# A change to a kernel

A Trainium2 kernel in raw Bass. Each change is traced through the code before it is run; then its result is given, and at the end why.

## The inputs

The reference program's inputs, by name, type and shape:

~~~text
L0_attn_x: float32 [32, 512, 256]
L0_attn_Wq: float32 [256, 256]
L0_attn_bq: float32 [256]
L0_attn_Wk: float32 [256, 256]
L0_attn_bk: float32 [256]
L0_attn_Wv: float32 [256, 256]
L0_attn_bv: float32 [256]
L0_attn_Wp: float32 [256, 256]
L0_attn_bp: float32 [256]
L0_attn_Wo: float32 [256, 256]
L0_attn_bo: float32 [256]
L0_attn_u: float32 [1, 16, 1, 16]
L0_attn_v: float32 [1, 16, 1, 16]
L0_ffn_gate_w: float32 [256, 8]
L0_ffn_w1: float32 [8, 256, 1024]
L0_ffn_w2: float32 [8, 1024, 256]
~~~

## The kernel

This version passes the check below. Parts that the changes do not touch are left out, as marked.

~~~python
from contextlib import ExitStack
import numpy as np
import concourse.bass as bass
from concourse import mybir
ALU = mybir.AluOpType
ACT = mybir.ActivationFunctionType
F32 = mybir.dt.float32
F32R = mybir.dt.float32r
BF16 = mybir.dt.bfloat16
U32 = mybir.dt.uint32
AX_X = mybir.AxisListType.X
P = 128
D = 256
DC = D // P
B = 32
S = 512
TT = S // P
H = 16
HD = D // H
NQ = 4
QH = H // NQ
GH = 2
ROWS = P // GH
COPIES = ROWS // HD
MH = P // HD
NE = 8
F = 1024
FC = F // P
CAP = 2 * S // NE
HALF = B // 2
GB = 4
# ... lines 32 to 37 stand in the diff
        return
    eng.wait_ge(sem, value)
def wait_alone(eng, sem, value):
    wait(eng, sem, value)
    if not isinstance(value, int):
        eng.nop(nofuse=True)
def first_apart(eng, n, body):
    body(0)
    with eng.Fori(1, n) as i:
        body(i)
def ends_apart(eng, n, body):
    body(0)
    with eng.Fori(1, n - 1) as i:
        body(i)
    body(n - 1)
class Shared:
    def __init__(self, nc, ctx):
        def sb(name, words, dt=F32):
            return ctx.enter_context(nc.sbuf_tensor(name, [P, words], dt))
        self.ident = sb("ident", P)
        self.picks = sb("picks", B * NE, U32)
        self.chosen = sb("chosen", B * NE)
        self.gathered = sb("gathered", 2 * GB * D)
        self.ring = sb("ring", 4 * TT * (S + 1))
# ... lines 62 to 75 left out
    return pool.indirect_dma_start(xg[:, g % 2, k], None, xn_d, bass.IndirectOffsetOnAxis(ap=picks[:, g * GB + k, e:e + 1], axis=0))
class Memory:
    def __init__(self, nc, ctx, phase):
        self.nc, self.ctx, self.phase = nc, ctx, phase
    def sb(self, name, shape, dt=F32):
        return self.ctx.enter_context(self.nc.sbuf_tensor(f"{self.phase}_{name}", shape, dt))
    def ps(self, name, shape):
        return self.ctx.enter_context(self.nc.psum_tensor(f"{self.phase}_{name}", shape, F32))
    def sem(self, name):
        return self.ctx.enter_context(self.nc.semaphore(f"{self.phase}_{name}"))
def shape_constants():
    pos = np.arange(S, dtype=np.float32)
    idx = np.arange(D // 2, dtype=np.float32)
    inv = (np.float32(1.0) / np.float32(10000.0) ** (np.float32(2.0) * idx / np.float32(D))).astype(np.float32)
    ang = (pos[:, None] * inv[None, :]).astype(np.float32)
    sinusoid = np.ascontiguousarray(np.concatenate([np.sin(ang), np.cos(ang)], axis=-1).astype(np.float32).T)
    ident = np.eye(P, dtype=np.float32)
# ... lines 93 to 103 stand in the diff
    NS = 4
    PACK = P // 4
    EARLY = 3
    LEAD = 5
    LAG = 2
    NX = 8
    NW = 4
    BH = 2 * H
    QUADS = 2 * NQ
    GROUPS = BH // GH
    NG8 = H // GH
    TILES = BH // MH
    QUERIES, KEYS = 0, 1
    ITERS = B // 2
    with ExitStack() as ctx:
        m = Memory(nc, ctx, "att")
# ... lines 120 to 126 stand in the diff
        wqkv = m.sb("wqkv", [P, 2, 3, DC, D], F32R)
        pos = m.sb("pos", [P, NG8, S], F32R)
        shifted = m.sb("shifted", [P, NX, TT, S])
        wst = shifted[:, 1].rearrange("p t s -> p (t s)").rearrange("p (k c n) -> p k c n", k=4, c=DC)
        sinus = shifted[:, 0].rearrange("p t s -> p (t s)")[:, 0:DC * S].rearrange("p (c s) -> p c s", c=DC)
        flat = shifted[:, :, :, :].rearrange("p k t s -> p (k t s)")
        xin, xn, xts = (flat[:, k * NS * TT * D:(k + 1) * NS * TT * D] for k in range(1, 4))
        xin = xin.rearrange("p (n t d) -> p n t d", n=NS, t=TT)
        xn = xn.rearrange("p (n t d) -> p n t d", n=NS, t=TT)
        xts = xts.rearrange("p (n c s) -> p n c s", n=NS, c=DC)
        xt = m.sb("xt", [P, 2, 2, DC, S], F32R)
# ... lines 138 to 144 stand in the diff
        val = m.sb("val", [P, 2, TT, H, HD + 1])
        xo = shared.ring[:, :].rearrange("p (k t c) -> p k t c", k=NW, t=TT)
        mn = m.sb("mn", [P, NX, TT])
        pt = m.sb("pt", [P, TT, S])
        osb = m.sb("osb", [P, 2, QH, P])
        rows = shared.gathered[:, DC * S:(DC + 2) * S].rearrange("p (h s) -> p h s", h=2)
        best = m.sb("best", [P, 2, CAP])
        first_row = m.sb("first_row", [P, 2])
        scores_t = pt[:, 0:2]
        probs = pt[:, 2:4].rearrange("p h (t r) -> p h t r", t=TT)
        small = osb[:, :, :, :].rearrange("p k h t -> p (k h t)")
        top, den, inv = (small[:, k * P:(k + 1) * P] for k in range(3))
        gw = small[:, 3 * P:3 * P + DC * (2 * PACK - NE)].rearrange("p (c n) -> p c n", c=DC)
        stats = small[:, 4 * P:4 * P + NS * TT * 6].rearrange("p (n t k) -> p n t k", n=NS, t=TT)
        mv = small[:, 5 * P:5 * P + NS * TT * 2].rearrange("p (n t k) -> p n t k", n=NS, t=TT)
        sd = small[:, 6 * P:6 * P + NS * TT].rearrange("p (n t) -> p n t", n=NS)
        rstd = small[:, 6 * P + NS * TT:6 * P + 2 * NS * TT].rearrange("p (n t) -> p n t", n=NS)
# ... lines 162 to 170 left out
        qn_k = qn[:, 1]
        op = m.ps("op", [P, S])
        mp = m.ps("mp", [P, S])
        bias_k, bias_p = vectors[:, 1], vectors[:, 2]
# ... lines 175 to 193 left out
        row = m.sem("row")
# ... lines 195 to 203 left out
        p_high = m.sem("p_high")
        p_low = m.sem("p_low")
        p_spread = m.sem("p_spread")
# ... lines 207 to 217 left out
        qv_high = m.sem("qv_high")
        qv_low = m.sem("qv_low")
        qu_high = m.sem("qu_high")
        qu_low = m.sem("qu_low")
        k_high = m.sem("k_high")
        k_low = m.sem("k_low")
        v_full = m.sem("v_full")
        v_ready = m.sem("v_ready")
        qv_full = m.sem("qv_full")
        qv_out = m.sem("qv_out")
        qu_full = m.sem("qu_full")
        qu_out = m.sem("qu_out")
        kd_full = m.sem("kd_full")
# ... lines 231 to 244 left out
        def even_group(kk, last):
            g = kk // GH + 1
            return g if kk % GH == 0 and not (last and g >= GROUPS) else None
        def odd_group(kk, last):
            g = (kk + 7) // GH
            return g if kk % GH == 1 and not (last and g >= GROUPS) else None
        def query_tile(kk, last):
            t = (kk + 3) // MH + 1
            return t if kk % MH == 5 and not (last and t >= TILES) else None
        def key_tile(kk, last):
            t = (kk - 3) // MH + 1
            return t if kk % MH == 3 and not (last and t >= TILES) else None
        def values_at(kk, last):
            half = {9: 0, H - 1: 1}.get(kk % H)
            return (kk // H + 1, half) if half is not None and not (last and kk // H + 1 >= 2) else None
# ... lines 260 to 266 left out
        def of_head(kk):
            j = kk % GH
            return slice(j * ROWS, (j + 1) * ROWS)
        with nc.Block() as block:
            @block.sync
            def _(sp):
# ... lines 273 to 290 left out
                sp.dma_start(spread[:, :, :, :].bitcast(F32), spread_d).then_inc(const_in, 16)
# ... lines 292 to 302 left out
                    if b:
                        store_xt(b - 1)
                    if b == 8:
                        sp.wait_ge(xt_stored[0], 16)
                        load_xt(0)
                store_xt(B - 1)
                def write_x(i, kk):
                    slot, turn = of_slot(kk)
                    wait_alone(sp, x_out, (i * BH + kk + 1) * 2)
                    wait_alone(sp, x_shifted[slot], (i * (BH // NX) + turn) * 16)
                    sp.dma_start(xs_d[slot].rearrange("(p t c) -> p t c", t=TT, c=S + 1), xo[:, kk % NW]).then_inc(x_written[slot], 16)
                def store_o(i, q):
                    wait_alone(sp, o_out, i * QUADS + q + 1)
                    at = bass.ds(i * 2 + q // NQ, 1)
                    dst = att_d[at].rearrange("o (q h v) t -> (o q) v h t", q=NQ, h=QH)
                    for t in range(TT):
                        sp.dma_start(dst[q % NQ, :, :, t * P:(t + 1) * P], osb[32 * t:32 * t + HD, q % 2]).then_inc(o_stored[q % 2], 16)
                    for t in range(TT):
# ... lines 321 to 327 stand in the diff
                load_xt(1)
                def body(i):
                    first = isinstance(i, int) and i == 0
                    last = isinstance(i, int) and i == ITERS - 1
                    for kk in range(BH):
                        if not (last and kk + LEAD - 1 >= BH):
                            write_x(i, kk + LEAD - 1)
                        if kk % H == 4 and not last:
                            load_xt(i * 2 + 2 + kk // H)
                        if kk % QH == 0 and not (first and kk < 2 * QH):
                            store_o(i, kk // QH - 2)
                        if last and kk == BH - 2:
                            for k in range(NX):
                                sp.wait_ge(x_written[k], B * H // NX * 16)
                            load_first(sp, w1, 0, w1s).then_inc(shared.w1_in, 16)
                            load_second(sp, w2, 0, w2s).then_inc(shared.w2_in, 16)
                ends_apart(sp, ITERS, body)
                store_o(ITERS - 1, QUADS - 2)
                store_o(ITERS - 1, QUADS - 1)
                for k in range(2):
                    sp.wait_ge(o_stored[k], B * NQ // 2 * 2 * TT * 16)
            @block.gpsimd
            def _(pool):
                pool.memset(val[:, :, :, :, :], 0.0).then_inc(ones_set, 1)
                wait_alone(pool, ones_set, 1)
                pool.memset(val[:, :, :, :, HD:HD + 1], 1.0).then_inc(ones_set, 1)
                pool.memset(xo[:, :, :, 0:1], 0.0).then_inc(edge_set, 1)
                def in_order(tile):
                    return tile.rearrange("p (q t) -> p t q", t=TT)
                def by_tile(tile):
                    return tile.rearrange("p (t q) -> p t q", t=TT)
# ... lines 359 to 367 stand in the diff
                    split_queries(v, 1, qv_full, qv_high, qv_low)
                def with_u(i, t):
                    v = i * TILES + t
                    wait_alone(pool, q_kept, v * 2 + 2)
                    split_queries(v, 0, qu_full, qu_high, qu_low)
# ... lines 373 to 382 stand in the diff
                    wait_alone(pool, k_full, (b - 1) * (H // MH))
                    wait_alone(pool, v_full, (b - 1) * 2)
                    pool.tensor_copy(xt[:, s, 0], xf[:, :, :]).then_inc(xt_high, 1)
                    wait_alone(pool, xt_high, b + 1)
                    pool.tensor_tensor(xt[:, s, 1], xf[:, :, :], xt[:, s, 0].bitcast(F32), ALU.subtract).then_inc(xt_low, 1)
                def read_x(i, kk):
                    slot, turn = of_slot(kk)
                    wait_alone(pool, x_written[slot], (i * (BH // NX) + turn + 1) * 16)
                    wait_alone(pool, t_full, (i * BH + kk - NX + 1) * TT)
                    pool.dma_start(shifted[:, slot], xs_d[slot][S:S + S * S].rearrange("(p t c) -> p t c", t=TT, c=S)).then_inc(x_shifted[slot], 16)
                split_xt(0, 0)
                pool.wait_ge(p_out_dve, NG8 // 2)
                pool.wait_ge(p_out_act, NG8 // 2)
# ... lines 396 to 402 stand in the diff
                    pool.wait_ge(xn_stored[n], 16 * (B // NS))
                    pool.wait_ge(xt_stored[n], 16 * (B // NS))
                read_x(0, 1)
                read_x(0, 2)
                with_v(0, 1)
                split_xt(1, 1)
                def body(i):
                    last = isinstance(i, int) and i == ITERS - 1
                    for kk in range(BH):
                        t = kk // MH + 1
                        if not (last and kk + LEAD - 2 >= BH):
                            read_x(i, kk + LEAD - 2)
                        if kk % MH == 4 and not (last and t >= TILES):
                            keys(i, t)
                        if kk % MH == 5 and not (last and t >= TILES):
                            with_u(i, t)
                        if kk % MH == 6 and t % 2 and not last:
                            split_xt(i * 2 + 2 + t // 2, t // 2)
                        if kk % MH == MH - 1 and not (last and t + 1 >= TILES):
# ... lines 422 to 425 left out
                for n in range(NS):
                    pool.wait_ge(xn_stored[n], 16 * (B // NS))
                by_batch = picks[:, :].rearrange("p (b e) -> p b e", e=NE)
                for g in range(2):
                    for k in range(GB):
                        gather_tokens(pool, xn_d, by_batch, xg, 0, g, k).then_inc(shared.x_in[g], 16)
            @block.scalar
            def _(act):
                act.wait_ge(eps_set, 1)
                def find_root(b):
                    act.wait_ge(aggr, (b + 1) * TT)
                    act.activation(sd[:, b % NS], mv[:, b % NS, :, 1], ACT.Sqrt, bias=eps).then_inc(root, 1)
                def copy_turned(b):
                    act.wait_ge(turned, b + 1)
                    wait(act, xt_stored[b % NS], b // NS * 16)
                    wait(act, scored, b - NS + 1)
                    act.activation(xts[:, b % NS].rearrange("p c (q t) -> p c q t", t=TT),
# ... lines 443 to 454 stand in the diff
                def keep_keys(i, t):
# ... lines 456 to 461 stand in the diff
                    if b:
                        copy_turned(b - 1)
                    if b == 3:
                        act.wait_ge(const_in, 16 * CONST_LOADS)
                    if b in (3, 4):
                        keep_positions(b - 3)
                    if b == 5:
                        act.activation(wqkv[:, 0], wst[:, 0:3], ACT.Copy).then_inc(w_high, 1)
                    if 6 <= b < 6 + NG8 // 2:
                        g = 2 * (b - 6) + 1
                        act.wait_ge(p_spread, g + 1)
                        act.activation(pos[:, g], op[:, :], ACT.Copy).then_inc(p_out_act, 1)
                    if b == 22:
                        act.wait_ge(biased, 2)
                        keep_queries(0, 0)
                    if b == 25:
                        keep_keys(0, 0)
                copy_turned(B - 1)
                def x_evacuate(i, kk, half):
                    if half == 0 and not (isinstance(i, int) and i * BH + kk < NW):
                        slot, turn = of_slot(kk - NW)
                        act.wait_ge(x_written[slot], (i * (BH // NX) + turn + 1) * 16)
                    act.wait_ge(x_full, (i * BH + kk) * 2 + half + 1)
                    act.activation(xo[:, kk % NW, 2 * half:2 * half + 2, 1:S + 1], xp[:, :, :], ACT.Copy).then_inc(x_out, 1)
                def exponential(i, kk, t):
                    act.wait_ge(added, (i * BH + kk) * TT + t + 1)
                    act.activation(shifted[:, kk % NX, t], shifted[:, kk % NX, t], ACT.Exp, bias=mn[:, kk % NX, t:t + 1],
                                   scale=-1.0).then_inc(exp_done, 1)
                def t_evacuate(i, kk):
                    n = i * BH + kk
                    act.wait_ge(t_full, (n + 1) * TT)
                    wait(act, o_full, n)
                    act.activation(pt[:, TT - 1], tp[:, 1], ACT.Copy).then_inc(t_out_act, 1)
                def o_evacuate(i, q):
                    u = i * QUADS + q
                    act.wait_ge(o_full, (u + 1) * QH)
                    wait(act, o_stored[q % 2], (u - q % 2) * (TT * 16))
# ... lines 499 to 512 left out
                def body(i):
                    first = isinstance(i, int) and i == 0
                    last = isinstance(i, int) and i == ITERS - 1
                    for kk in range(BH):
# ... lines 517 to 535 left out
                        if kk % QH == 2 and not (first and kk < QH):
                            o_evacuate(i, kk // QH - 1)
# ... lines 538 to 544 left out
            def _(dve):
                dve.memset(eps, EPS).then_inc(eps_set, 1)
                dve.memset(gw, 0.0).then_inc(padded, 1)
                def statistics(b):
                    dve.wait_ge(x_in[b % NS], (b // NS + 1) * 16)
                    for t in range(TT):
                        dve.bn_stats(stats[:, b % NS, t], xin[:, b % NS, t]).then_inc(stat, 1)
                    dve.wait_ge(stat, (b + 1) * TT)
                    for t in range(TT):
                        dve.bn_aggr(mv[:, b % NS, t], stats[:, b % NS, t]).then_inc(aggr, 1)
                def normalise(b):
                    k = b % NS
                    dve.wait_ge(root, b + 1)
                    dve.reciprocal(rstd[:, k], sd[:, k]).then_inc(recip, 1)
                    dve.wait_ge(recip, b + 1)
                    wait(dve, xn_stored[k], b // NS * 16)
                    wait(dve, turned, b - NS + 1)
                    for t in range(TT):
# ... lines 563 to 570 stand in the diff
                    dve.wait_ge(qv_full, v + 1)
                    wait(dve, x_full, (v - 1) * GH * 2)
                    dve.tensor_copy(qv[:, g % 2], mp[:, :]).then_inc(qv_out, 1)
                def qu_evacuate(i, g):
                    v = i * GROUPS + g
                    dve.wait_ge(qu_full, v + 1)
                    wait(dve, s_full, (v - 1) * GH * TT)
                    dve.tensor_copy(qu[:, g % 2], mp[:, :]).then_inc(qu_out, 1)
                def kd_evacuate(i, g):
                    v = i * GROUPS + g
                    dve.wait_ge(kd_full, v + 1)
                    wait(dve, s_full, (v - 1) * GH * TT)
                    dve.tensor_copy(kd[:, g % 2], mp[:, :]).then_inc(kd_out, 1)
                def stage_v(i, bb, half):
                    b = i * 2 + bb
                    dve.wait_ge(v_full, b * 2 + half + 1)
                    wait(dve, o_full, (b - 1) * H)
                    dve.tensor_tensor(val[:, bb % 2, 2 * half:2 * half + 2, :, 0:HD],
                                      mp[:, :].rearrange("p (t h v) -> p t h v", t=2, h=H),
                                      bv[:, :].rearrange("p (h v) -> p h v", h=H).unsqueeze(1).to_broadcast([P, 2, H, HD]),
                                      ALU.add).then_inc(v_ready, 1)
                def add(i, kk, t):
# ... lines 593 to 597 left out
                    dve.tensor_tensor_reduce(out=shifted[:, kk % NX, t], in0=sp_[:, t % 2], in1=shifted[:, kk % NX, t], scale=-0.25,
                                             scalar=-NEG, op0=ALU.add, op1=ALU.min,
                                             accum_out=mn[:, kk % NX, t:t + 1]).then_inc(added, 1)
                def t_evacuate(i, kk, t):
                    n = i * BH + kk
                    dve.wait_ge(t_full, n * TT + t + 1)
                    if t == 0:
                        wait(dve, o_full, n)
                    dve.tensor_copy(pt[:, t], tp[:, t % 2]).then_inc(t_out_dve, 1)
                def pick(n):
                    k, j = divmod(n, 6)
                    h, eight = j % 2, slice(8 * k, 8 * k + 8)
                    wait(dve, taken[h], 3 * k + j // 2)
                    if j < 2:
                        dve.max(best[:, h, eight], rows[:, h]).then_inc(taken[h], 1)
                    elif j < 4:
                        dve.max_index(where[:, h, eight], best[:, h, eight], rows[:, h]).then_inc(taken[h], 1)
                    else:
                        dve.match_replace(rows[:, h], best[:, h, eight], rows[:, h], -1.0).then_inc(taken[h], 1)
                def list_tokens():
# ... lines 618 to 620 left out
                    for h in range(2):
                        dve.wait_ge(listed, h + 1)
                        dve.tensor_scalar(token[:, h], token[:, h], first_row[:, h:h + 1], None, ALU.add).then_inc(listed, 1)
                def keep_lists():
                    dve.wait_ge(back, 1)
                    dve.tensor_copy(picks[:, :], mp[:, 0:2 * P]).then_inc(picked, 1)
                    dve.tensor_copy(chosen[:, :], mp[:, 2 * P:4 * P]).then_inc(picked, 1)
                statistics(0)
                for b in range(B):
# ... lines 630 to 632 left out
                    if b == 2:
                        dve.wait_ge(const_in, 16 * CONST_LOADS)
                        for k in range(2):
                            dve.tensor_tensor(bias_q[:, k], vectors[:, 0], vectors[:, 3 + k], ALU.add).then_inc(biased, 1)
                    if b in (4, 5):
                        position_lows(b - 4)
                    if b == 6:
                        dve.wait_ge(w_high, 1)
                        dve.tensor_tensor(wqkv[:, 1], wst[:, 0:3], wqkv[:, 0].bitcast(F32), ALU.subtract).then_inc(w_low, 1)
                    if 7 <= b < 7 + NG8 // 2:
                        g = 2 * (b - 7)
                        dve.wait_ge(p_spread, g + 1)
                        dve.tensor_copy(pos[:, g], mp[:, :]).then_inc(p_out_dve, 1)
# ... lines 646 to 661 left out
                dve.tensor_tensor(p3, g3, top.unsqueeze(2).to_broadcast(over_experts), ALU.subtract).then_inc(step, 1)
                qu_evacuate(0, 0)
                dve.wait_ge(exped, 1)
                dve.tensor_reduce(den, p3, AX_X, ALU.add).then_inc(step, 1)
# ... lines 666 to 669 left out
                add(0, 0, 0)
                dve.wait_ge(by_expert, 1)
                dve.tensor_copy(rows[:, :, :], tp[:, :, :]).then_inc(row, 1)
                dve.wait_ge(row, 1)
                def body(i):
                    first = isinstance(i, int) and i == 0
                    last = isinstance(i, int) and i == ITERS - 1
                    for kk in range(BH):
# ... lines 678 to 680 left out
                        add(i, kk, 1)
                        add(i, kk, 2)
# ... lines 683 to 689 left out
                        add(i, kk, 3)
                        if not (last and kk == BH - 1):
                            add(i, kk + 1, 0)
# ... lines 693 to 714 left out
            def _(pe):
                def turn_batch(b):
                    pe.wait_ge(normed, b + 1)
                    wait(pe, copied, b - 1)
                    for c in range(DC):
                        for t in range(TT):
                            ins = pe.transpose(quad[:, b % 2, c, t * P:(t + 1) * P], xn[:, b % NS, t, c * P:(c + 1) * P], ident[:, :])
                    ins.then_inc(turned, 1)
                def score(b):
                    pe.wait_ge(copied, b + 1)
                    group, v = b // 4, b % 4
                    of_group = slice(group % 4 * PACK, (group % 4 + 1) * PACK)
                    for c in range(DC):
                        ins = pe.matmul(tp[of_group, group // 4, :], gw[:, c, PACK - NE - v * NE:2 * PACK - NE - v * NE],
                                        xts[:, b % NS, c, :], start=(v == 0 and c == 0), stop=(v == 3 and c == DC - 1))
                    ins.then_inc(scored, 1)
                def project_positions(c):
# ... lines 732 to 748 stand in the diff
                        for c in range(DC):
                            ins = pe.matmul(mp[:, :], wqkv[:, wi, k, c, t % DC * P:(t % DC + 1) * P], xt[:, s, xi, c, :],
                                            start=(n == 0 and c == 0), stop=(n == 2 and c == DC - 1))
                    ins.then_inc(sem, 1)
                def project_q(i, t):
                    pe.wait_ge(xt_low, i * 2 + t // DC + 1)
                    project(0, t, q_full)
                def project_k(i, t):
                    project(1, t, k_full)
                def project_v(i, bb, half):
                    s = bb % 2
                    for t in range(2):
                        tok = (2 * half + t) * P
                        for n, (wi, xi) in enumerate(SPLITS):
                            for c in range(DC):
                                ins = pe.matmul(mp[:, t * D:(t + 1) * D], xt[:, s, xi, c, tok:tok + P], wqkv[:, wi, 2, c, :],
                                                start=(n == 0 and c == 0), stop=(n == 2 and c == DC - 1))
# ... lines 766 to 784 stand in the diff
                        pe.wait_ge(q_kept, (i * TILES + query_tile(kk, last) + 1) * 2)
                    elif kk % MH == 3 and key_tile(kk, last) is not None:
                        pe.wait_ge(k_kept, i * TILES + key_tile(kk, last) + 1)
                    elif values_at(kk, last):
                        pe.wait_ge(v_ready, v_done)
                    elif lists_at(i, kk):
                        pe.wait_ge(picked, 2)
                    elif odd_group(kk, last) is not None:
                        pe.wait_ge(qv_out, i * GROUPS + odd_group(kk, last) + 1)
                def position(i, kk, t):
                    n = i * BH + kk
                    if t == 0:
                        pe.wait_ge(qv_out, i * GROUPS + kk // GH + 1)
                    if t % 2 == 0:
                        wait(pe, x_out, n * 2 + t // 2)
                    rows = of_head(kk)
                    ins = pe.matmul(xp[:, t % 2, :], qv[rows, kk // GH % 2, t * P:(t + 1) * P], pos[rows, kk // GH % NG8, :], start=True, stop=True)
                    if t % 2:
                        ins.then_inc(x_full, 1)
                def content(i, kk, t):
                    n = i * BH + kk
                    if t == 0:
                        pe.wait_ge(qu_out, i * GROUPS + kk // GH + 1)
                        pe.wait_ge(kd_out, i * GROUPS + kk // GH + 1)
                    wait(pe, added, n * TT + t - 1)
                    rows = of_head(kk)
                    pe.matmul(sp_[:, t % 2, :], qu[rows, kk // GH % 2, t * P:(t + 1) * P], kd[rows, kk // GH % 2, :],
                              start=True, stop=True).then_inc(s_full, 1)
                def scores(i, kk, half, last):
                    for t in (2 * half, 2 * half + 1):
# ... lines 815 to 819 left out
                def turn(i, kk, c):
                    n = i * BH + kk
                    pe.wait_ge(exp_done, (n + 1) * TT)
                    if c == 1:
                        wait(pe, t_out_act, n)
                    else:
                        wait(pe, t_out_dve, n * (TT - 1) + max(c - 1, 0))
# ... lines 827 to 829 left out
                def times_values(i, kk):
                    n = i * BH + kk
                    pe.wait_ge(v_ready, (i * 2 + kk // H + 1) * 2)
                    if kk % QH == 0:
                        wait(pe, o_out, i * QUADS + kk // QH)
                    for c in range(TT):
                        if c < TT - 1:
                            pe.wait_ge(t_out_dve, n * (TT - 1) + c + 1)
                        else:
                            pe.wait_ge(t_out_act, n + 1)
                        for t in range(TT):
                            ins = pe.matmul(op[32 * t:32 * t + HD + 1, kk % QH * P:(kk % QH + 1) * P], val[:, kk // H % 2, c, kk % H, :],
                                            pt[:, c, t * P:(t + 1) * P], start=(c == 0), stop=(c == TT - 1))
                    ins.then_inc(o_full, 1)
                pe.wait_ge(gate_in, 32)
                for b in range(B):
                    turn_batch(b)
                    if b:
                        score(b - 1)
                    if b == 2:
                        pe.wait_ge(const_in, 16 * CONST_LOADS)
# ... lines 851 to 857 stand in the diff
                        pe.wait_ge(w_low, 1)
                        pe.wait_ge(xt_low, 1)
                        pe.wait_ge(p_out_dve, NG8 // 2)
                        project_v(0, 0, 0)
                    if b == 17:
                        pe.wait_ge(v_ready, 1)
                        project_v(0, 0, 1)
                    if b == 20:
                        pe.wait_ge(v_ready, 2)
                        project_q(0, 0)
                    if b == 23:
                        pe.wait_ge(q_kept, 2)
                        project_k(0, 0)
                    if b == 26:
                        pe.wait_ge(k_kept, 1)
                        spread_qv(0, 0)
                    if b == 29:
                        pe.wait_ge(qv_out, 1)
# ... lines 876 to 909 left out
                pe.wait_ge(row, 1)
                def body(i):
                    first = isinstance(i, int) and i == 0
                    last = isinstance(i, int) and i == ITERS - 1
                    for kk in range(BH):
# ... lines 915 to 947 left out
                        if lists_at(i, kk):
                            pe.wait_ge(listed, 4)
                            for h in range(2):
                                pe.transpose(mp[:, h * P:(h + 1) * P], token[:, h], ident[:, :])
                                ins = pe.transpose(mp[:, (2 + h) * P:(3 + h) * P], best[:, h], ident[:, :])
# ... lines 953 to 964 left out
def ffn_phase(nc, x, Wo, bo, w1, w2, xn_d, shared, ffn_d, att_d, sums_d, inv_d, mid_d, out):
    MIX = 1
    with ExitStack() as ctx:
# ... lines 968 to 978 left out
        w1p = m.sb("w1p", [P, 2, DC, F], F32R)
        w2p = m.sb("w2p", [P, 2, FC, D], F32R)
        xp = m.sb("xp", [P, 2, 2, DC, GB * CAP], F32R)
        hp = m.sb("hp", [P, 2, 2, FC, S], F32R)
        sums = m.sb("sums", [P, B * H * S // P])
        wo = m.sb("wo", [P, DC, D])
        bob = m.sb("bob", [P, D])
        heads = m.sb("heads", [P, 2 * 2, DC, S])
        tokens = m.sb("tokens", [P, 2 * 2, TT, D])
        yb = m.sb("yb", [P, 2, TT, D], BF16)
# ... lines 989 to 1041 left out
        with nc.Block() as block:
            @block.sync
            def _(sp):
# ... lines 1045 to 1052 left out
                for g in range(NG):
                    rows = ffn_d[g * GB * S:(g + 1) * GB * S].rearrange("(p k r) d -> p k (r d)", p=P, r=TT)
                    sp.dma_start(rows, zero.unsqueeze(1).to_broadcast([P, GB * S // P // TT, TT * D])).then_inc(zeroed[g], 16)
# ... lines 1056 to 1061 left out
                def load_mid(b, s):
                    wait_alone(sp, a_full, b - 1)
                    sp.dma_start(att[:, s], att_d[bass.ds(b, 1)].rearrange("o (c p) t -> p (o c) t", p=P)).then_inc(m_in[s], 16)
                    for c in range(DC):
                        of_c = inv_d[bass.ds(b, 1), c * (H // DC):(c + 1) * (H // DC)]
                        sp.dma_start(inv[:, s, c], of_c.rearrange("o h t -> (o h) t").unsqueeze(1).to_broadcast([H // DC, HD, S])
# ... lines 1068 to 1073 left out
                def load_mids(g):
# ... lines 1075 to 1077 left out
                    wait(sp, stored[g % 2], g // 2 * GB * 16)
                    for k in range(GB):
                        sp.dma_start(result(g, k), mid_d[g * GB + k].rearrange("(p t) d -> p t d", p=P)).then_inc(t_in[g % 2], 16)
                def load_sums(g):
                    sp.wait_ge(y_stored[g % 2], ((NE - 1) * NG // 2 + g // 2 + 1) * GB * 16)
                    for k in range(GB):
                        b = g * GB + k
                        wait(sp, rounded, (g - 1) * GB + k + 1)
# ... lines 1086 to 1119 left out
            def _(pool):
# ... lines 1121 to 1125 left out
                def scatter(t):
# ... lines 1127 to 1129 left out
                    for k in range(GB):
                        wait_alone(pool, y_out, t * GB + k + 1)
                        pool.indirect_dma_start(ffn_d, bass.IndirectOffsetOnAxis(ap=picks[:, g * GB + k, e:e + 1], axis=0),
                                                ys[:, g % 2, k], None, compute_op=ALU.add).then_inc(y_stored[g % 2], 16)
                def prepare(b):
                    pool.wait_ge(m_in[b % 2], (b // 2 + 1) * 64)
                    pool.tensor_tensor(att[:, b % 2], att[:, b % 2], inv[:, b % 2], ALU.mult).then_inc(divided, 1)
                    pool.tensor_tensor(xi[:, b % 2], xi[:, b % 2], bob[:, :].unsqueeze(1).to_broadcast([P, TT, D]), ALU.add).then_inc(biased, 1)
# ... lines 1138 to 1151 left out
            def _(act):
                def split_w1(e, f):
                    wait(act, up_full, (e * NG - 1) * FC + f + 1)
                    act.wait_ge(w1_in, (e + 1) * 16)
                    cols = slice(f * P, (f + 1) * P)
                    act.activation(w1p[:, 0, :, cols], w1s[:, :, cols], ACT.Copy).then_inc(w1_high, 1)
                def split_w2(e, half):
                    wait(act, (y_half, y_full)[half], e * NG * GB)
                    act.wait_ge(w2_in, (e + 1) * 16)
                    rows = slice(half * FC // 2, (half + 1) * FC // 2)
                    act.activation(w2p[:, 0, rows], w2s[:, rows, :], ACT.Copy).then_inc(w2_high, 1)
                def split_x(e, g):
                    t = e * NG + g
                    act.wait_ge(x_turned, t + 1)
                    wait(act, up_full, (t - 1) * FC)
                    act.activation(xp[:, g % 2, 0], tx[:, :, :], ACT.Copy).then_inc(x_high, 1)
                def round_sum(g, k):
                    b = g * GB + k
                    act.wait_ge(r_in[k], (g + 1) * 16)
                    wait(act, summed, b - 1)
                    act.activation(yb[:, k % 2], ysum[:, k], ACT.Copy).then_inc(rounded, 1)
                def body(e, mixing=False):
                    last = isinstance(e, int) and e == NE - 1
                    for g in range(NG):
                        t = e * NG + g
                        for f in range(FC):
                            act.wait_ge(up_full, t * FC + f + 1)
                            if f == 0:
                                wait(act, y_full, (t - 1) * GB)
                            act.activation(hp[:, g % 2, 0, f], up[:, f % 4], ACT.Gelu_apprx_tanh).then_inc(h_high, 1)
                            wait(act, h_low, t * FC + f - 1)
# ... lines 1183 to 1199 left out
            def _(dve):
                def split_x(e, g):
                    t = e * NG + g
                    dve.wait_ge(x_high, t + 1)
                    dve.tensor_tensor(xp[:, g % 2, 1], tx[:, :, :], xp[:, g % 2, 0].bitcast(F32), ALU.subtract).then_inc(x_low, 1)
                def y_evacuate(e, g, k):
                    t = e * NG + g
                    dve.wait_ge(y_full, t * GB + k + 1)
                    if k == 0:
                        wait(dve, y_stored[g % 2], (e * (NG // 2) + g // 2) * (GB * 16))
                    prob = probs[:, g % NG * GB + k, bass.ds(e + g // NG, 1)]
                    dve.tensor_scalar(ys[:, g % 2, k], yp[:, k % 2, 0:D], prob, None, ALU.mult).then_inc(y_out, 1)
                def split_w1(e, f):
                    dve.wait_ge(w1_high, e * FC + f + 1)
                    cols = slice(f * P, (f + 1) * P)
                    dve.tensor_tensor(w1p[:, 1, :, cols], w1s[:, :, cols], w1p[:, 0, :, cols].bitcast(F32), ALU.subtract).then_inc(w1_low, 1)
                def split_w2(e, half):
                    dve.wait_ge(w2_high, e * 2 + half + 1)
                    rows = slice(half * FC // 2, (half + 1) * FC // 2)
                    dve.tensor_tensor(w2p[:, 1, rows], w2s[:, rows, :], w2p[:, 0, rows].bitcast(F32), ALU.subtract).then_inc(w2_low, 1)
                def mid_evacuate(b, s):
                    dve.wait_ge(biased, b + 1)
                    dve.wait_ge(a_full, b + 1)
                    wait(dve, m_stored[s], (b // 2) * 16 if isinstance(b, int) else (b - s) * 8)
                    dve.tensor_tensor(mid[:, s], ap, xi[:, s], ALU.add).then_inc(m_out, 1)
                def add_sum(g, k):
# ... lines 1226 to 1228 left out
                    dve.tensor_tensor(result(g, k), result(g, k), yb[:, k % 2], ALU.add).then_inc(summed, 1)
                def body(e, mixing=False):
                    first = isinstance(e, int) and e == 0
                    last = isinstance(e, int) and e == NE - 1
                    for g in range(NG):
                        t = e * NG + g
                        for f in range(FC):
                            dve.wait_ge(h_full, t * FC + f + 1)
                            dve.tensor_tensor(hp[:, g % 2, 1, f], hf[:, f % 2], hp[:, g % 2, 0, f].bitcast(F32),
                                              ALU.subtract).then_inc(h_low, 1)
# ... lines 1239 to 1263 left out
            def _(pe):
                def down(e, g, k, half):
                    t = e * NG + g
                    if half == 0:
                        if k == 0:
                            pe.wait_ge(h_low, (t + 1) * FC)
                        wait(pe, y_out, t * GB + k - 1)
                    if k == 0:
                        pe.wait_ge(w2_low, e * 2 + half + (1 if g >= 0 else -1))
                    for f in range(4 * half, 4 * half + 4):
# ... lines 1274 to 1276 left out
                    ins.then_inc((y_half, y_full)[half], 1)
# ... lines 1278 to 1284 left out
                def turn(e, g, after_mix=None):
                    t = e * NG + g
                    pe.wait_ge(x_in[g % 2], (e * (NG // 2) + g // 2 + 1) * (GB * 16))
                    wait(pe, x_low, t)
                    if after_mix is not None:
                        wait(pe, m_out, after_mix + 1)
# ... lines 1291 to 1294 left out
                def body(e, mixing=False):
# ... lines 1296 to 1299 left out
                    for g in range(NG):
                        t = e * NG + g
                        pe.wait_ge(x_low, t + 1)
                        for f in range(FC):
                            if g == 0:
                                pe.wait_ge(w1_low, e * FC + f + 1)
                            wait(pe, h_full, t * FC + f - 3)
# ... lines 1307 to 1322 left out
def build(nc, x, Wq, bq, Wk, bk, Wv, bv, Wp, bp, Wo, bo, u, v, gate_w, w1, w2, out):
    names = ("sinusoid", "ident", "first_row", "spread")
# ... lines 1325 to 1327 left out
    ffn_d = nc.dram_tensor("ffn_d", [B * S, D], F32).ap()
# ... lines 1329 to 1335 left out
    with ExitStack() as ctx:
        shared = Shared(nc, ctx)
        attention_phase(nc, x, gate_w, weights, w1, w2, (c["sinusoid"], c["ident"], c["first_row"], c["spread"]), xn_d, xt_d, xs_d,
# ... lines 1339 to 1343 left out
def kernel(**inputs):
# ... lines 1345 to 1350 left out
    for name in _INS:
        a = _np.ascontiguousarray(inputs[name])
        arrays[f"in_{name}_dram"] = a
        args.append(nc.dram_tensor(f"in_{name}_dram", a.shape, _mybir.dt.from_np(a.dtype), kind="ExternalInput").ap())
    for i, (shape, dtype) in enumerate(_OUTS):
        dt = _mybir.dt.from_np(_np.dtype(dtype))
        args.append(nc.dram_tensor(f"out_{i}_dram", shape, dt, kind="ExternalOutput").ap())
# ... lines 1358 to 1361 left out
~~~

## The check

Each version is built for the chip and then run in the instruction-level simulator with its race detector on. The run must end, and the outputs must be finite and agree with the reference within bounds. A version can fail by a data race, a semaphore race, a deadlock, NaN or inf, wrong values, a read of memory that it has not written, or a refusal by the build. The simulator fills memory that was never written with NaN and refuses most reads of bytes that still belong to an earlier tile.

## Change 1, to the kernel above

~~~diff
--- before.py
+++ after.py
@@ -32,6 +32,8 @@
 NG = B // GB
 EPS = 1e-5
 NEG = -3.0e38
+FORMER = slice(0, P // 2)
+LATER = slice(P // 2, P)
 SPLITS = ((0, 0), (0, 1), (1, 0))
 def wait(eng, sem, value):
     if isinstance(value, int) and value <= 0:
@@ -93,11 +95,12 @@
     first_row = (np.arange(2)[None, :] * HALF + np.arange(P)[:, None] // NE).astype(np.float32) * np.float32(S)
     picks_high = ((1, 1, 0, 0), (1, 0, 1, 0))
     spread = np.zeros((P, 2, 2, P), np.float32)
-    for head in range(MH):
+    for head in range(QH):
         for kind in range(2):
             for copy in range(COPIES):
-                row = head % GH * ROWS + copy * HD
-                spread[head * HD:(head + 1) * HD, kind, 1 - picks_high[kind][copy], row:row + HD] = np.eye(HD)
+                column = head % GH * ROWS + copy * HD
+                row = head * HD if picks_high[kind][copy] else P // 2 + head * HD
+                spread[row:row + HD, kind, head // GH, column:column + HD] = np.eye(HD)
     return sinusoid, ident, first_row, spread
 def attention_phase(nc, x, gate_w, w, w1, w2, consts, xn_d, xt_d, xs_d, att_d, sums_d, shared):
     sin_d, ident_d, first_row_d, spread_d = consts
@@ -120,7 +123,7 @@
         ident, picks, chosen = shared.ident, shared.picks, shared.chosen
         w1s, w2s = shared.weights()
         xg = shared.tokens()
-        spread = m.sb("spread", [P, 2, 2, P], F32R)
+        spread = m.sb("spread", [P, 2, QH // GH, P], F32R)
         vectors = m.sb("vectors", [P, 5, DC])
         bias_q = m.sb("bias_q", [P, 2, DC])
         bv = m.sb("bv", [P, D])
@@ -138,7 +141,7 @@
         xf = shared.gathered[:, 0:DC * S].rearrange("p (c s) -> p c s", c=DC)
         qn = m.sb("qn", [P, 2, S])
         qc = m.sb("qc", [P, 2, 2, S], F32R)
-        kc = m.sb("kc", [P, 2, 2, S], F32R)
+        kc = m.sb("kc", [P, 2, S], F32R)
         qu = m.sb("qu", [P, 2, S], F32R)
         qv = m.sb("qv", [P, 2, S], F32R)
         kd = m.sb("kd", [P, 2, S], F32R)
@@ -321,7 +324,7 @@
                         row = 32 * t + HD
                         sp.dma_start(sums_d[at].rearrange("o (q h) t -> (o q) h t", q=NQ)[q % NQ:q % NQ + 1, :, t * P:(t + 1) * P],
                                      osb[row:row + 1, q % 2]).then_inc(o_stored[q % 2], 16)
-                sp.wait_ge(p_low, DC)
+                sp.wait_ge(p_low, DC * 2)
                 sp.wait_ge(w_low, 1)
                 for k in range(LEAD - 1):
                     write_x(0, k)
@@ -359,9 +362,15 @@
                 def split_queries(v, k, spread_full, high, low):
                     wait_alone(pool, spread_full, v * (MH // GH))
                     pool.tensor_copy(by_tile(qc[:, k, 0]), in_order(qn[:, k])).then_inc(high, 1)
-                    wait_alone(pool, high, v + 1)
-                    pool.tensor_tensor(by_tile(qc[:, k, 1]), in_order(qn[:, k]), by_tile(qc[:, k, 0].bitcast(F32)),
+                    wait_alone(pool, high, v * 3 + 1)
+                    pool.tensor_tensor(by_tile(qc[LATER, k, 1]), in_order(qn[LATER, k]), by_tile(qc[LATER, k, 0].bitcast(F32)),
+                                       ALU.subtract).then_inc(high, 1)
+                    wait_alone(pool, high, v * 3 + 2)
+                    pool.tensor_tensor(by_tile(qc[LATER, k, 0]), in_order(qn[FORMER, k]), by_tile(qc[FORMER, k, 0].bitcast(F32)),
                                        ALU.subtract).then_inc(low, 1)
+                    wait_alone(pool, low, v + 1)
+                    pool.tensor_copy(by_tile(qc[FORMER, k, 1]), in_order(qn[LATER, k])).then_inc(high, 1)
+                    wait_alone(pool, high, v * 3 + 3)
                 def with_v(i, t):
                     v = i * TILES + t
                     wait_alone(pool, q_kept, v * 2 + 2)
@@ -373,10 +382,15 @@
                 def keys(i, t):
                     v = i * TILES + t
                     wait_alone(pool, k_kept, v + 1)
-                    wait_alone(pool, kd_full, (v - 1) * (MH // GH))
-                    pool.tensor_copy(kc[:, t % 2, 0], qn_k).then_inc(k_high, 1)
-                    wait_alone(pool, k_high, v + 1)
-                    pool.tensor_tensor(kc[:, t % 2, 1], qn_k, kc[:, t % 2, 0].bitcast(F32), ALU.subtract).then_inc(k_low, 1)
+                    wait_alone(pool, kd_full, v * (MH // GH))
+                    pool.tensor_copy(kc[:, 0], qn_k).then_inc(k_high, 1)
+                    wait_alone(pool, k_high, v * 3 + 1)
+                    pool.tensor_tensor(kc[LATER, 1], qn_k[LATER], kc[LATER, 0].bitcast(F32), ALU.subtract).then_inc(k_high, 1)
+                    wait_alone(pool, k_high, v * 3 + 2)
+                    pool.tensor_tensor(kc[LATER, 0], qn_k[FORMER], kc[FORMER, 0].bitcast(F32), ALU.subtract).then_inc(k_low, 1)
+                    wait_alone(pool, k_low, v + 1)
+                    pool.tensor_copy(kc[FORMER, 1], qn_k[LATER]).then_inc(k_high, 1)
+                    wait_alone(pool, k_high, v * 3 + 3)
                 def split_xt(b, s):
                     wait_alone(pool, xt_in, (b + 1) * 16)
                     wait_alone(pool, q_full, (b - 1) * (H // MH))
@@ -396,7 +410,7 @@
                 with_v(0, 0)
                 keys(0, 0)
                 with_u(0, 0)
-                pool.wait_ge(p_low, DC)
+                pool.wait_ge(p_low, DC * 2)
                 pool.wait_ge(w_low, 1)
                 read_x(0, 0)
                 for n in range(NS):
@@ -443,12 +457,16 @@
                                    quad[:, b % 2].rearrange("p c (t q) -> p c q t", t=TT), ACT.Copy).then_inc(copied, 1)
                 def keep_positions(c):
                     act.wait_ge(p_full, c + 1)
-                    act.activation(kc[:, c, 0], (mp, op)[c][:, :], ACT.Identity, bias=bias_p[:, c:c + 1]).then_inc(p_high, 1)
+                    act.activation(qc[:, c, 0], (mp, op)[c][:, :], ACT.Identity, bias=bias_p[:, c:c + 1]).then_inc(p_high, 1)
+                    act.activation(qc[FORMER, c, 1], (mp, op)[c][LATER, :], ACT.Identity, bias=bias_p[LATER, c:c + 1]).then_inc(p_high, 1)
                 def keep_queries(i, t):
                     v = i * TILES + t
                     act.wait_ge(q_full, v + 1)
+                    wait(act, qu_high, v * 3)
                     wait(act, qu_low, v)
+                    wait(act, qv_high, v * 3)
                     wait(act, qv_low, v)
+                    wait(act, k_high, v * 3)
                     wait(act, k_low, v)
                     for k in range(2):
                         act.activation(qn[:, k], mp[:, :], ACT.Identity, bias=bias_q[:, k, t % DC:t % DC + 1]).then_inc(q_kept, 1)
@@ -456,6 +474,7 @@
                     v = i * TILES + t
                     act.wait_ge(k_full, v + 1)
                     act.wait_ge(qv_low, v + 1)
+                    act.wait_ge(qv_high, v * 3 + 3)
                     act.activation(qn_k, mp[:, :], ACT.Identity, bias=bias_k[:, t % DC:t % DC + 1]).then_inc(k_kept, 1)
                 for b in range(B):
                     find_root(b)
@@ -563,8 +582,11 @@
                         ins = dve.tensor_scalar(xn[:, k, t], xin[:, k, t], mv[:, k, t, 0:1], rstd[:, k, t:t + 1], ALU.subtract, ALU.mult)
                     ins.then_inc(normed, 1)
                 def position_lows(c):
-                    dve.wait_ge(p_high, c + 1)
-                    dve.scalar_tensor_tensor(kc[:, c, 1], (mp, op)[c][:, :], bias_p[:, c:c + 1], kc[:, c, 0].bitcast(F32), ALU.add,
+                    dve.wait_ge(p_high, c * 2 + 1)
+                    dve.scalar_tensor_tensor(qc[LATER, c, 1], (mp, op)[c][LATER, :], bias_p[LATER, c:c + 1], qc[LATER, c, 0].bitcast(F32), ALU.add,
+                                             ALU.subtract).then_inc(p_low, 1)
+                    dve.wait_ge(p_low, c * 2 + 1)
+                    dve.scalar_tensor_tensor(qc[LATER, c, 0], (mp, op)[c][FORMER, :], bias_p[FORMER, c:c + 1], qc[FORMER, c, 0].bitcast(F32), ALU.add,
                                              ALU.subtract).then_inc(p_low, 1)
                 def qv_evacuate(i, g):
                     v = i * GROUPS + g
@@ -732,17 +754,16 @@
                     for k in range(DC):
                         ins = pe.matmul((mp, op)[c][:, :], wst[:, 3, k, c * P:(c + 1) * P], sinus[:, k, :], start=(k == 0), stop=(k == DC - 1))
                     ins.then_inc(p_full, 1)
-                def spread_out(bank, kind, g, high, low):
-                    rows = slice(g % (MH // GH) * GH * HD, (g % (MH // GH) + 1) * GH * HD)
-                    pe.matmul(bank, spread[rows, kind, 0, :], high[rows, :], start=True, stop=False)
-                    return pe.matmul(bank, spread[rows, kind, 1, :], low[rows, :], start=False, stop=True)
+                def spread_out(bank, kind, g, stacked):
+                    half = g % (MH // GH) // (QH // GH)
+                    return pe.matmul(bank, spread[:, kind, g % (QH // GH), :], stacked[:, half], start=True, stop=True)
                 def spread_positions(g):
                     if g % 2:
                         wait(pe, p_out_act, g // 2)
                     else:
                         wait(pe, p_out_dve, g // 2)
                     c = g * GH // MH
-                    spread_out((mp, op)[g % 2][:, :], KEYS, g, kc[:, c, 0], kc[:, c, 1]).then_inc(p_spread, 1)
+                    spread_out((mp, op)[g % 2][:, :], KEYS, g, qc[:, c]).then_inc(p_spread, 1)
                 def project(k, t, sem):
                     s = t // DC % 2
                     for n, (wi, xi) in enumerate(SPLITS):
@@ -766,19 +787,19 @@
                     ins.then_inc(v_full, 1)
                 def spread_qv(i, g):
                     v = i * TILES + g // (MH // GH)
-                    pe.wait_ge(qv_high, v + 1)
                     pe.wait_ge(qv_low, v + 1)
-                    spread_out(mp[:, :], QUERIES, g, qc[:, 1, 0], qc[:, 1, 1]).then_inc(qv_full, 1)
+                    pe.wait_ge(qv_high, v * 3 + 3)
+                    spread_out(mp[:, :], QUERIES, g, qc[:, 1]).then_inc(qv_full, 1)
                 def spread_qu(i, g):
                     v = i * TILES + g // (MH // GH)
-                    pe.wait_ge(qu_high, v + 1)
                     pe.wait_ge(qu_low, v + 1)
-                    spread_out(mp[:, :], QUERIES, g, qc[:, 0, 0], qc[:, 0, 1]).then_inc(qu_full, 1)
+                    pe.wait_ge(qu_high, v * 3 + 3)
+                    spread_out(mp[:, :], QUERIES, g, qc[:, 0]).then_inc(qu_full, 1)
                 def spread_kd(i, g):
                     t = g // (MH // GH)
-                    pe.wait_ge(k_high, i * TILES + t + 1)
                     pe.wait_ge(k_low, i * TILES + t + 1)
-                    spread_out(mp[:, :], KEYS, g, kc[:, t % 2, 0], kc[:, t % 2, 1]).then_inc(kd_full, 1)
+                    pe.wait_ge(k_high, (i * TILES + t) * 3 + 3)
+                    spread_out(mp[:, :], KEYS, g, kc).then_inc(kd_full, 1)
                 def odd_done(i, kk, last):
                     v_done = i * 4 + 2 + 2 * ((kk + 1) // H) + (1 if (kk + 1) % H > 9 else 0)
                     if kk % MH == 5 and query_tile(kk, last) is not None:
@@ -851,7 +872,8 @@
                     if b in (2, 3):
                         project_positions(b - 2)
                     if 6 <= b < 6 + NG8 // 2:
-                        pe.wait_ge(p_low, DC)
+                        pe.wait_ge(p_low, DC * 2)
+                        pe.wait_ge(p_high, DC * 2)
                         spread_positions(2 * (b - 6))
                         spread_positions(2 * (b - 6) + 1)
                     if b == 14:
~~~

### Trace

1. Hunks, in order.
- Constants FORMER (partitions 0 to 63) and LATER (64 to 127) are added.
- `shape_constants`: `spread` is rebuilt for heads 0 to 3, with high rows at `head * HD`, low rows at 64 + `head * HD`, and index `head // GH`.
- `spread` SBUF shape is [P, 2, QH // GH, P]; `kc` shrinks to [P, 2, S].
- sp, pool and PE wait `p_low` at `DC * 2`; PE also waits `p_high`.
- `split_queries` and `keys` become four Pool instructions each, with three `high` increments and one `low`.
- ACT `keep_positions` writes `qc` twice from mp/op; `keep_queries` and `keep_keys` gain waits.
- DVE `position_lows` has two instructions per c.
- PE `spread_out` is one K = 128 matmul; its callers pass `qc[:, c]`, `qc[:, 1]`, `qc[:, 0]` and `kc`.

2. Sizes. HD = 16, MH = 8, GH = 2, QH = 4, MH // GH = 4, QH // GH = 2, TILES = 4, GROUPS = 16. The `spread` tile stays [128, 2, 2, 128], matching the numpy array. `kc` loses 2·512 words per partition, so space only falls.

3. Do the values still come out? `stacked[:, 0]` should hold high(former) on 0-63 and low(former) on 64-127; `stacked[:, 1]` should hold high(later) and low(later). Group g = 5: g % 4 = 1, half = 0, index 1, so heads 2 and 3 of the tile, at rows 32 to 63 and 96 to 127. Spread index `head // GH` = 1 for heads 2 and 3, with columns 0.. and 64... Group 7: half = 1, index 1, heads 6 and 7, whose former-relative rows are 32 to 63. The old index was `1 - picks_high`: 1 took high, 0 took low; the new row choice is the same. Adding high and low in two matmuls is replaced by disjoint rows of one contraction, each column taking one row. The values agree. Unused rows are multiplied by zero, so all 128 rows must be finite, which step 4 must show.

4. `split_queries`, v = 0: copy writes `qc[:, k, 0]` on all rows, high = 1. Wait 1; `qc[LATER, k, 1]` = qn later minus high later, high = 2. Wait 2; `qc[LATER, k, 0]` is overwritten with the former low, low = 1. Its old contents were last read by the second instruction, finished at high = 2. Wait low 1; `qc[FORMER, k, 1]` takes the rounded later rows, high = 3. All four quarters are written. At v = 1 the waits are 4, 5, 2, 6. Only Pool increments, each increment is waited before the next, and no value can be met by another instruction. The skill's GPSIMD page warns that a Pool instruction reading partitions that another core wrote needs a semaphore wait; here each shift across 64 partitions reads data behind such a wait.

5. Shapes and operands: `qc[LATER, k, 1]` is [64, 512], viewed as [64, 4, 128] by `by_tile`; `in_order(qn[FORMER, k])` gives [64, 4, 128]. Both inputs of each subtraction start on the same partition; only the output moves by 64. Starts are 0 or 64, everything is SBUF for Pool. `qn_k[LATER]` slices an AP of [128, 512]. `kc` goes as a tensor handle into `stacked[:, half]`, which yields [128, 512]. The Trainium skill does not say that a Pool output must start where its inputs do.

6. Reuse of `qc` by queries. `wait_alone(pool, spread_full, v * (MH // GH))`: v = 1 needs four spreads, meaning all groups of tile 0. Every group now reads both partition halves of one `qc` half, and the wait covers all four.

7. `qc` now also holds positions. PE reads `qc[:, c]` for groups 0 to 7 at b = 6 to 9. Who overwrites first? Pool `with_v(0, 0)`, after `pool.wait_ge(p_out_dve, NG8 // 2)` and the ACT twin. Each evacuation follows its `p_spread`, so all eight matmuls have finished. That closes the alias.

8. Single-buffered `kc`: `keys(0, 1)` at Pool kk = 4 waits `kd_full` ≥ 4, formerly 0. Can this deadlock? `even_group` gives g = 3 at kk = 4, and no kd wait appears in the odd list, so group 3 is spread by PE within kk = 4. The PE even section is left out. Pool has already issued read_x(0, 7) before blocking. The first consumer of tile 1 is group 4, at kk = 6. `with_u(0, 1)` waits similarly for `qu_full` ≥ 4. Middle: keys(0, 2) at kk = 12 needs 8, with group 7 at kk = 12. Wrap: kk = 28, t = 4, needs 16, with group 15 at kk = 28; group 16 follows at kk = 30. Last trip: t = 4 is skipped. No cycle.

9. ACT: `keep_queries` v = 2 is for PE kk = 5, and needs `k_high` ≥ 6, from keys(0, 1) at Pool kk = 4, satisfied by step 8. `qu_high` ≥ 6 needs with_u(0, 1) at Pool kk = 5, which needs group 3. `qv_high` ≥ 6 is with_v(0, 1) in the prologue. `keep_keys(0, 0)` needs `qv_high` ≥ 3, produced after q_kept = 2; no circular need. Last reads of qn by the fourth Pool instruction are covered by these high counts.

10. Positions. ACT c = 0: the first activation gives p_high 1, the second (mp LATER into `qc[FORMER, 0, 1]`) gives 2. DVE waits only `c * 2 + 1` = 1, then reads mp LATER. Can ACT's second read and DVE's read of one bank × quadrant overlap? The PSUM page says even two reads collide. The p_high wait alone does not exclude it. ACT issues these at its b = 3, though, and find_root(4) comes after them. DVE takes position_lows(0) at b = 4, and `normalise(4)` waits `root` ≥ 5, which find_root(4) posts. ACT's queue is strict FIFO, and the printed `ins.then_inc(normed, 1)` relies likewise on a last instruction covering its predecessors on DVE. Same for c = 1: b = 4 against root ≥ 6 at b = 5. The call of `normalise(b)` stands in left-out lines 630 to 632, ahead of the printed branch if it is there; this is the one doubt.

11. DVE instructions: the first reads `qc[LATER, c, 0]` and writes `qc[LATER, c, 1]`; after p_low ≥ 2c + 1 the second overwrites `qc[LATER, c, 0]` from former rows. ACT's second write is on FORMER, disjoint. One PSUM tensor, one SBUF tensor and a scalar on the same quadrant as the SBUF tensor: the two-SBUF-input hang rule is not met. Totals are p_low = 4 and p_high = 4, as PE waits before b = 6 rewrites mp and op.

12. Matmul: K = 128, M = 128, N = 512 fills one bank; start and stop on one matmul leave no accumulation across groups. PE waits low and `high` v·3 + 3 before each in `spread_qv`, `spread_qu` and `spread_kd`.

13. Weighing: values, ordering and counts close. The riskiest access is ACT's second read of mp beside `position_lows`, closed by `dve.wait_ge(root, b + 1)` if normalise precedes it; failing that, a PSUM bank conflict would be met first. The forecast is a pass.

Verdict before the run: it passes the check (chance of passing: 80 in 100).

### Result

The version passed the check. It also gave the right result on a Trainium2 chip.

## Why change 1 passed

A near version failed with a data race:

~~~text
RaceCondition: Serialization hazard (Pool instruction with Q7 core 0 reading SBUF partitions 64-79 then Pool instruction with Q7 core 4 reading SBUF partitions 64-79): the earlier instruction is Pool instruction #18 and engine Pool is only synchronized with Pool instructions through #16 when the current instruction issues; two Q7 cores both reading, or both writing, the same 16 SBUF partitions at the same time can corrupt data and hang the Pool engine (seen on trn2 hardware). Make the Pool engine wait for the earlier instruction's completion before it issues the current one.
Earlier instruction:
[cut]
~~~

From that version to this one:

~~~diff
--- before.py
+++ after.py
@@ -369,5 +369,7 @@
                     pool.tensor_tensor(by_tile(qc[LATER, k, 0]), in_order(qn[FORMER, k]), by_tile(qc[FORMER, k, 0].bitcast(F32)),
                                        ALU.subtract).then_inc(low, 1)
+                    wait_alone(pool, low, v + 1)
                     pool.tensor_copy(by_tile(qc[FORMER, k, 1]), in_order(qn[LATER, k])).then_inc(high, 1)
+                    wait_alone(pool, high, v * 3 + 3)
                 def with_v(i, t):
                     v = i * TILES + t
@@ -387,5 +389,7 @@
                     wait_alone(pool, k_high, v * 3 + 2)
                     pool.tensor_tensor(kc[LATER, 0], qn_k[FORMER], kc[FORMER, 0].bitcast(F32), ALU.subtract).then_inc(k_low, 1)
+                    wait_alone(pool, k_low, v + 1)
                     pool.tensor_copy(kc[FORMER, 1], qn_k[LATER]).then_inc(k_high, 1)
+                    wait_alone(pool, k_high, v * 3 + 3)
                 def split_xt(b, s):
                     wait_alone(pool, xt_in, (b + 1) * 16)
~~~

The riskiest place is the end of each four-instruction Pool split. `pool.tensor_copy(by_tile(qc[FORMER, k, 1]), in_order(qn[LATER, k]))` has an input starting at partition 64, so Q7 core 0 reads 64-79. The next split begins with a full-width copy, in which core 4 reads 64-79. The message states the rule: two cores both reading, or both writing, the same 16 partitions at once is a hazard, seen on trn2. That no bytes are changed does not excuse it.

`wait_alone(pool, high, v * 3 + 3)`, and in `keys` `wait_alone(pool, k_high, v * 3 + 3)`, hold the engine until the last copy completes. The near version lacks them and the `low` or `k_low` wait before that copy. Its message fits: #18 is unawaited, and Pool is synchronized only through #16. The third instruction is also covered now: its core 0 writes 64-79, which core 4 writes in a full-width copy.

The message does not name the pair. Likely it is the last copy of `keys(0, 0)` and the first of `with_u(0, 0)`. After `with_v(0, 0)`, `keys` waits `k_kept`, which ACT posts only after `qv_high` reaches 3. In the kernel before the change, the replaced split instructions all spanned partitions from 0, so each core kept its own 16.

The trace in hindsight. The forecast was right. Step 4 did the most, listing both added waits and "each increment is waited before the next", but it tested only data written by another core. It never compared which core reads 64-79 in the fourth copy and in the next full-width one; step 5 left shifted starts unresolved.

Step 3 is false in "1 took high, 0 took low" of the old index: with `1 - picks_high`, index 0 took high and 1 took low. The conclusion stands, since the new row choice follows `picks_high` directly.

Step 10 rested on left-out lines for the place of `normalise(b)`, and step 8 on the left-out PE section. The pass and the chip run agree with no fault at either; neither shows the unseen lines.

To carry over. When Pool instructions begin to mix operands starting at partition 64 with full-width ones, work out which Q7 core reads and writes each 16 partitions in neighbouring instructions, the next routine's first one included. Check that a completion wait separates them even where both only read.
